# A change to a kernel

A Trainium2 kernel in Tile for eight cores. Each change is traced through the code before it is run; then its result is given, and at the end why.

## The inputs

From the reference program:

~~~python
kernel_name = 'mk_adj_resnorm_d2_adj_r2_97d3ad'
~~~

The reference program's inputs, by name, type and shape, before any split over the cores:

~~~text
x: bfloat16 [4096, 128]
adj: bfloat16 [4096, 4096]
L0_gnn_W_proj: bfloat16 [128, 128]
L0_gnn_b_proj: bfloat16 [128]
L0_gnn_W_gcn: bfloat16 [128, 128]
L0_gnn_b_gcn: bfloat16 [128]
L1_gnn_node_weight: bfloat16 [256, 128]
L1_gnn_node_bias: bfloat16 [128]
L1_gnn_edge_weight: bfloat16 [128, 128]
L1_gnn_edge_bias: bfloat16 [128]
~~~

## The kernel

This version passes the check below.

~~~python
import concourse.bass as bass
from concourse import mybir
from concourse.masks import make_identity
BF = mybir.dt.bfloat16
F32 = mybir.dt.float32
ALU = mybir.AluOpType
ACTF = mybir.ActivationFunctionType
ENG = mybir.EngineType
GROUPS = [list(range(8))]
EPS = 1e-5
TOP = 350
LIMIT = 350.0
def input_shard_spec():
    return {
        "adj": (("core_a", "core_b", "hbm"), None),
        "x": (("core_a", "core_b", "hbm"), None),
    }
def kernel(tc, ins, outs):
    nc = tc.nc
    adj, x, out = ins["adj"], ins["x"], outs[0]
    with (
        tc.sbuf_pool(name="big", bufs=1) as big,
        tc.sbuf_pool(name="const", bufs=1) as const,
        tc.sbuf_pool(name="work", bufs=2) as work,
        tc.psum_pool(name="pw", bufs=2) as pw,
    ):
        row = lambda v: v.rearrange("(a o) -> a o", a=1)
        at = [big.tile([128, 32, 256], BF, name=f"at{h}") for h in range(2)]
        pmt = [big.tile([128, 32 * 256 + 16 * h], BF, name=f"pm{h}") for h in range(2)]
        pm = [t[:, 0:8192].rearrange("p (k i) -> p k i", i=256) for t in pmt]
        nm = [big.tile([128, 32, 256], BF, name=f"nm{h}") for h in range(2)]
        nats = {0: big.tile([128, 4096], BF, name="nat0"), 1: big.tile([128, 4096], BF, name="nat1")}
        nats[2] = nats[0]
        xT = const.tile([128, 512], BF, name="xT")
        h2T = const.tile([128, 512], BF, name="h2T")
        Gm = const.tile([128, 4, 128], BF, name="Gm")
        G = big.tile([128, 8, 4, 128], BF, name="G")
        S = [big.tile([128, 32, 128], BF, name=f"S{q}") for q in range(2)] * 2
        wp = const.tile([128, 128], BF, name="wp")
        wg = const.tile([128, 128], BF, name="wg")
        bp = const.tile([128, 1], BF, name="bp")
        wr = const.tile([128, 3, 128], BF, name="wr")
        wl = const.tile([128, 3, 128], BF, name="wl")
        wd = const.tile([128, 5, 128], BF, name="wd")
        bg = const.tile([128, 128], BF, name="bg")
        bne = const.tile([128, 128], BF, name="bne")
        bnc = const.tile([128, 128], BF, name="bnc")
        diag = const.tile([128, 512], BF, name="diag")
        ones = const.tile([128, 128], BF, name="ones")
        ident = const.tile([128, 128], BF, name="ident")
        sel = const.tile([128, 2, 2, 128], BF, name="sel")
        xo = const.tile([128, 4, 128], BF, name="xo")
        mhalf = const.tile([128, 4], F32, name="mhalf")
        epst = const.tile([128, 1], F32, name="epst")
        warm = const.tile([128, 1], F32, name="warm")
        x1 = [const.tile([128, 128], BF, name=f"x1{q}") for q in range(4)]
        xp = [const.tile([128, 128], BF, name=f"xp{q}") for q in range(4)]
        every = [const.tile([128, 8, 128], BF, name=f"every{q}") for q in range(4)]
        def load_t(q):
            nc.sync.dma_start_transpose(
                out=at[q // 2][:, :, (q % 2) * 128:(q % 2 + 1) * 128],
                in_=adj[q * 128:(q + 1) * 128, :])
        def load_n(q, g):
            nc.sync.dma_start(out=nats[q][:, g * 1024:(g + 1) * 1024], in_=adj[q * 128:(q + 1) * 128, g * 1024:(g + 1) * 1024])
        def ln_a(src):
            st = work.tile([128, 6], F32, name="st")
            mv = work.tile([128, 2], F32, name="mv", bufs=4)
            ve = work.tile([128, 1], F32, name="ve")
            rs = work.tile([128, 1], F32, name="rs", bufs=4)
            nc.vector.bn_stats(st[:], src)
            nc.vector.bn_aggr(mv[:], st[:])
            nc.vector.tensor_scalar(ve[:], mv[:, 1:2], EPS, None, ALU.add)
            nc.gpsimd.tensor_tensor(rs[:], ve[:], mhalf[:, 0:1], ALU.pow)
            return mv, rs
        def u_piece(q, g):
            h, o = q // 2, (q % 2) * 128
            src = at[h][:, g * 8:g * 8 + 8, o:o + 128]
            r = work.tile([128, 8, 128], BF, name="r", bufs=2)
            u = work.tile([128, 8, 128], BF, name="u", bufs=4)
            nc.vector.tensor_scalar(r[:], src, 0.0, None, ALU.max)
            nc.vector.tensor_tensor(u[:], r[:], src, ALU.mult)
            nc.scalar.activation(S[q][:, g * 8:g * 8 + 8, :], u[:], ACTF.Tanh)
        l0 = {}
        def l0_mm(q, g):
            if g == 0:
                l0[q] = pw.tile([128, 512], F32, name="ps")
                nc.tensor.matmul(l0[q][:, :128], ones[:], bg[:], start=True, stop=False)
            for k in range(g * 8, g * 8 + 8):
                nc.tensor.matmul(l0[q][:, :128], S[q][:, k, :], G[:, k // 4, k % 4, :], start=False, stop=(k == 31))
        def l0_ln_a(q):
            ps = l0[q]
            y = work.tile([128, 128], F32, name="y", bufs=4)
            nc.vector.scalar_tensor_tensor(y[:], ps[:, :128], 0.0, xo[:, q, :], ALU.max, ALU.add)
            mv, rs = ln_a(y[:])
            return q, y, mv, rs
        def l0_ln_b(a):
            q, y, mv, rs = a
            nc.vector.tensor_scalar(xp[q][:, 1:128], y[:, 1:128], mv[:, 0:1], rs[:], ALU.subtract, ALU.mult)
            return lambda: nc.gpsimd.tensor_scalar(x1[q][:], y[:], mv[:, 0:1], rs[:], ALU.subtract, ALU.mult)
        def mask(eng, m, h, e):
            dst = (None, pm, nm)[m]
            v = lambda a: a[:].rearrange("p (r e) i -> p e r i", e=4)[:, e]
            if eng is nc.scalar:
                nc.scalar.activation(v(dst[h]), v(at[h]), ACTF.Sign)
            else:
                nc.vector.tensor_scalar(v(dst[h]), v(at[h]), 0.0, None, (ALU.is_gt, ALU.is_lt)[m - 1])
        def exchange(dst, src, pat):
            with tc.collective(replica_groups=GROUPS, shared_outs=[dst], sems=1) as cc:
                n = cc.remote_dma_broadcast_einops(dst, src, remote_sem=cc.sems[0], repeat=pat)
                cc.wait_inc(cc.sems[0], n, acquire=[dst])
        def evac(eng, dst, src):
            if eng is nc.scalar:
                nc.scalar.copy(dst, src)
            else:
                nc.vector.tensor_copy(dst, src)
        with tc.manual_schedule(engines={ENG.PE, ENG.DVE, ENG.Activation, ENG.SP}):
            with tc.psum_pool(name="pa", bufs=1, reuse_waits="tile") as pa:
                acc = [[pa.tile([128, 256], F32, name=f"acc{m}0")] for m in range(3)]
                mats = [at, pm, nm]
                def l1_mm(e, m, h, last=3):
                    for r in range(8):
                        nc.tensor.matmul(acc[m][h][:], every[e][:, r, :], mats[m][h][:, r * 4 + e, :],
                                         start=(e == 0 and r == 0), stop=(e == last and r == 7))
                nc.vector.memset(ones[:], 1.0)
                nc.vector.memset(epst[:], EPS)
                nc.sync.dma_start(out=xo[:], in_=x[:, :].rearrange("(t p) f -> p t f", p=128))
                nc.scalar.dma_start(out=wp[:], in_=ins["L0_gnn_W_proj"][:, :])
                nc.sync.dma_start(out=wg[:], in_=ins["L0_gnn_W_gcn"][:, :])
                make_identity(nc, ident[:])
                nc.gpsimd.dma_start(out=bp[:], in_=ins["L0_gnn_b_proj"].rearrange("(p a) -> p a", a=1))
                for g in range(4):
                    load_n(0, g)
                load_n(1, 0)
                nc.scalar.activation(warm[:], epst[:], ACTF.Tanh)
                nc.vector.memset(bg[:], 0.0)
                nc.vector.memset(mhalf[:], -0.5)
                for q in range(4):
                    nc.vector.memset(xp[q][:], 1.0)
                nc.vector.memset(bne[:], 0.0)
                nc.vector.memset(sel[:], 0.0)
                nc.gpsimd.dma_start(out=bg[0:1, :], in_=row(ins["L0_gnn_b_gcn"]))
                with tc.psum_pool(name="pe", bufs=1, reuse_waits="tile") as pe:
                    tps = {}
                    def tr(q, g):
                        tp = pe.tile([128, 8, 128], BF, name="tp", bufs=3)
                        for k in range(8):
                            kk = g * 8 + k
                            nc.tensor.transpose(tp[:, k, :], nats[q][:, kk * 128:(kk + 1) * 128], ident[:])
                        tps[q, g] = tp
                    def ev(eng, q, g):
                        o = (q % 2) * 128
                        evac(eng, at[q // 2][:, g * 8:(g + 1) * 8, o:o + 128], tps[q, g][:])
                    V, A = nc.vector, nc.scalar
                    def keep_warm(n):
                        for g in range(n):
                            nc.tensor.matmul(acc[2][0][:, 0:128], ones[:], ones[:], start=True, stop=True)
                    keep_warm(21)
                    tp = pe.tile([128, 8, 128], BF, name="tp", bufs=3)
                    for t in range(4):
                        nc.tensor.transpose(tp[:, t, :], xo[:, t, :], ident[:])
                    nc.vector.tensor_copy(xT[:], tp[:, 0:4, :].rearrange("p a b -> p (a b)"))
                    ps = pw.tile([128, 512], F32, name="ps")
                    nc.tensor.matmul(ps[:], wp[:], xT[:], start=True, stop=True)
                    nc.scalar.activation(h2T[:], ps[:], ACTF.Tanh, bias=bp[:])
                    tr(0, 0)
                    ev(V, 0, 0)
                    ps = pw.tile([128, 512], F32, name="ps")
                    for t in range(4):
                        nc.tensor.matmul(ps[:, t * 128:(t + 1) * 128], h2T[:, t * 128:(t + 1) * 128], wg[:], start=True, stop=True)
                    nc.scalar.copy(Gm[:].rearrange("p a b -> p (a b)"), ps[:])
                    exchange(G[:], Gm[:], "R p t o -> S p R t o")
                    tr(0, 1)
                    ev(A, 0, 1)
                    u_piece(0, 0)
                    nc.vector.memset(nats[1][:, 1024:1025], 0.0)
                    for g in (1, 2, 3):
                        load_n(1, g)
                    tr(0, 2)
                    tr(0, 3)
                    ev(V, 0, 2)
                    ev(A, 0, 3)
                    u_piece(0, 1)
                    u_piece(0, 2)
                    tr(1, 0)
                    u_piece(0, 3)
                    nc.vector.memset(nats[2][:, 0:1], 0.0)
                    for g in range(4):
                        load_n(2, g)
                    ev(V, 1, 0)
                    u_piece(1, 0)
                    keep_warm(10)
                    l0_mm(0, 0)
                    l0_mm(0, 1)
                    l0_mm(0, 2)
                    tr(1, 1)
                    l0_mm(0, 3)
                    ln0 = l0_ln_a(0)
                    ev(V, 1, 1)
                    tr(1, 2)
                    tr(1, 3)
                    fin0 = l0_ln_b(ln0)
                    ev(A, 1, 2)
                    ev(A, 1, 3)
                    u_piece(1, 1)
                    exchange(every[0][:], xp[0][:], "R p f -> S p R f")
                    load_t(3)
                    l0_mm(1, 0)
                    tr(2, 0)
                    tr(2, 1)
                    l1_mm(0, 0, 0)
                    l0_mm(1, 1)
                    tr(2, 2)
                    u_piece(1, 2)
                    u_piece(1, 3)
                    l0_mm(1, 2)
                    l0_mm(1, 3)
                    mask(V, 1, 0, 0)
                    mask(V, 2, 0, 0)
                    ev(V, 2, 0)
                    ev(A, 2, 1)
                    l1_mm(0, 1, 0)
                    tr(2, 3)
                    l1_mm(0, 2, 0)
                    ln1 = l0_ln_a(1)
                    ev(V, 2, 2)
                    ev(A, 2, 3)
                    mask(A, 2, 1, 0)
                    u_piece(2, 0)
                    mask(V, 1, 1, 0)
                    fin1 = l0_ln_b(ln1)
                    exchange(every[1][:], xp[1][:], "R p f -> S p R f")
                    nc.vector.memset(wr[:, 0, 0:1], 0.0)
                    nc.vector.memset(diag[:], 0.0)
                    u_piece(2, 1)
                with tc.psum_pool(name="pb", bufs=1, reuse_waits="tile") as pb:
                    for m in range(3):
                        acc[m].append(pb.tile([128, 256], F32, name=f"acc{m}1"))
                    for m in range(3):
                        l1_mm(0, m, 1)
                    mask(V, 1, 0, 1)
                    u_piece(2, 2)
                    u_piece(2, 3)
                    l1_mm(1, 0, 0)
                    l1_mm(1, 1, 0)
                    mask(V, 2, 0, 1)
                    for g in range(4):
                        l0_mm(2, g)
                    l1_mm(1, 2, 0)
                    mask(V, 1, 1, 1)
                    mask(A, 2, 1, 1)
                    for m in range(3):
                        l1_mm(1, m, 1)
                    u_piece(3, 0)
                    u_piece(3, 1)
                    ln2 = l0_ln_a(2)
                    u_piece(3, 2)
                    fin2 = l0_ln_b(ln2)
                    exchange(every[2][:], xp[2][:], "R p f -> S p R f")
                    u_piece(3, 3)
                    for g in range(4):
                        l0_mm(3, g)
                    mask(V, 1, 0, 2)
                    mask(V, 2, 0, 2)
                    mask(A, 2, 1, 2)
                    mask(V, 1, 0, 3)
                    ln3 = l0_ln_a(3)
                    mask(V, 2, 0, 3)
                    fin3 = l0_ln_b(ln3)
                    exchange(every[3][:], xp[3][:], "R p f -> S p R f")
                    for m in range(3):
                        l1_mm(2, m, 0)
                    l1_mm(2, 0, 1)
                    mask(A, 2, 1, 3)
                    fin0()
                    fin1()
                    fin2()
                    fin3()
                    pid = nc.gpsimd.partition_id()
                    nw, ew = ins["L1_gnn_node_weight"], ins["L1_gnn_edge_weight"]
                    nc.sync.dma_start(out=wr[:, 0, :], in_=ew[:, :])
                    nc.sync.dma_start(out=wr[:, 1:3, :], in_=nw.rearrange("(s p) o -> p s o", s=2))
                    nc.sync.dma_start(out=wl[:, 0, :], in_=ew[0:1, :].partition_broadcast(128))
                    for s in range(2):
                        nc.sync.dma_start(out=wl[:, 1 + s, :], in_=nw[s * 128:s * 128 + 1, :].partition_broadcast(128))
                    nc.sync.dma_start(out=bne[0:1, :], in_=row(ins["L1_gnn_node_bias"]))
                    nc.sync.dma_start(out=bne[1:2, :], in_=row(ins["L1_gnn_edge_bias"]))
                    flat = adj[:, :].flatten()
                    body = flat[bass.ds(pid * 512, 511 * 4097)].rearrange("(a b) -> a b", b=4097)[:, 0:1].rearrange("a b -> b a")
                    last = flat[bass.ds(pid * 512 + 511 * 4097, 1)].rearrange("(a b) -> a b", b=1)
                    with nc.allow_non_contiguous_dma(reason="diagonal"):
                        for r in range(2):
                            nc.gpsimd.dma_start(out=diag[r:r + 1, 0:511], in_=body)
                            nc.gpsimd.dma_start(out=diag[r:r + 1, 511:512], in_=last)
                    for s in range(2):
                        for t in range(2):
                            nc.vector.tensor_copy(sel[:, s, t, s * 64:(s + 1) * 64], ident[:].rearrange("p (c u) -> p u c", u=2)[:, t, :])
                    def center(dst, src, n):
                        nc.vector.tensor_reduce(wm[:, 0:n], src, op=ALU.add, axis=mybir.AxisListType.X)
                        for m in range(n):
                            nc.vector.scalar_tensor_tensor(dst[:, m, :], wm[:, m:m + 1].broadcast_to([128, 128]), -1.0 / 128, src[:, m, :], ALU.mult, ALU.add)
                    wm = const.tile([128, 4], F32, name="wm")
                    wf = const.tile([128, 4, 128], F32, name="wf")
                    nc.vector.tensor_tensor(wf[:, 0:3, :], wr[:], wl[:], ALU.subtract)
                    nc.vector.tensor_copy(wf[:, 3, :], bne[:])
                    center(wf, wf, 4)
                    nc.vector.tensor_copy(wd[:, 0:3, :], wf[:, 0:3, :])
                    nc.vector.tensor_tensor(wd[:, 3, :], wf[:, 1, :], wf[:, 2, :], ALU.add)
                    nc.vector.tensor_scalar(wd[:, 4, :], wf[:, 2, :], -1.0, None, ALU.mult)
                    nc.vector.tensor_copy(bnc[:], wf[:, 3, :])
                    mask(V, 1, 1, 2)
                    mask(V, 1, 1, 3)
                    allf = [const.tile([128, 8, 2, 128], BF, name=f"allf{h}") for h in range(2)]
                    nc.scalar.activation(warm[:], epst[:], ACTF.Sqrt)
                    xT3 = const.tile([128, 128], BF, name="xT3")
                    ym = const.tile([128, 128], BF, name="ym")
                    ya = const.tile([128, 8, 128], BF, name="ya")
                    flags = const.tile([1, 8, 2], BF, name="flags")
                    cnt = const.tile([1, 4], F32, name="cnt")
                    mine = const.tile([1, 2], BF, name="mine")
                    flag = const.tile([1, 1], mybir.dt.int32, name="flag")
                    ops, accs = {}, {}
                    with tc.collective(replica_groups=GROUPS, shared_outs=[a[:] for a in (*allf, flags, ya)], sems=3 + 4) as cc:
                        def bias(h, banks):
                            for t in range(2):
                                ops[h, t] = ps = banks[t][:, 0:128]
                                nc.tensor.matmul(ps, diag[:, h * 256:h * 256 + 256].rearrange("p (c u) -> p u c", u=2)[:, t, :], bnc[:], start=True, stop=False)
                                for s in range(2):
                                    nc.tensor.matmul(ps, sel[:, s, t, :], x1[h * 2 + s][:], start=False, stop=False)
                        def count(h):
                            nc.vector.tensor_reduce(cnt[:, h:h + 1], acc[1][h][0:1, :], op=ALU.max, axis=mybir.AxisListType.X)
                        def cp(eng, m, h):
                            if h not in accs:
                                accs[h] = work.tile([128, 3, 256], BF, name="accs")
                            evac(eng, accs[h][:, m, :], acc[m][h][:])
                        def proj(h, t, m, stop=None):
                            w = m if h == 0 or m == 0 else m + 2
                            nc.tensor.matmul(ops[h, t], accs[h][:, m, :].rearrange("p (c u) -> p u c", u=2)[:, t, :], wd[:, w, :], start=False, stop=(m == 2) if stop is None else stop)
                        def ln_out(cc, h, queues):
                            fin = work.tile([128, 2, 128], BF, name="fin")
                            sq = work.tile([128, 2, 128], BF, name="sq")
                            rs = work.tile([128, 2], F32, name="rs2")
                            for t in range(2):
                                nc.scalar.activation(sq[:, t, :], ops[h, t], ACTF.Square, accum_out=rs[:, t:t + 1])
                            nc.scalar.activation(rs[:], rs[:], ACTF.Sqrt, bias=epst[:], scale=1.0 / 128)
                            nc.vector.reciprocal(rs[:], rs[:])
                            nc.vector.tensor_scalar(fin[:, 0, :], ops[h, 0], rs[:, 0:1], None, ALU.mult)
                            nc.scalar.activation(fin[:, 1, :], ops[h, 1], ACTF.Copy, scale=rs[:, 1:2])
                            pieces = 1 if h == 0 else 4
                            n = 128 // pieces
                            for g in range(pieces):
                                sem, ps = cc.sems[h * (1 + g)], slice(g * n, g * n + n)
                                inc = cc.remote_dma_broadcast_einops(allf[h][ps], fin[ps], remote_sem=sem, repeat="R p t f -> S p R t f")
                                cc.wait_inc(sem, inc, acquire=[allf[h][ps]])
                            for g in range(pieces):
                                ps = slice(g * n, g * n + n)
                                queues[g % 2].dma_start(
                                    out=out[:, :].rearrange("(r h p t) f -> h p r (t f)", r=8, h=2, t=2)[h, ps],
                                    in_=allf[h][ps].rearrange("p r t f -> p r (t f)"))
                        ps = pw.tile([128, 1024], BF, name="ps")
                        nc.tensor.transpose(ps[:, 0:128], xp[3][:], ident[:])
                        nc.scalar.copy(xT3[:], ps[:, 0:128])
                        l1_mm(3, 1, 0)
                        l1_mm(3, 0, 0)
                        cp(A, 1, 0)
                        ps = pw.tile([128, 512], F32, name="ps")
                        nc.tensor.matmul(ps[:, 0:128], xT3[:], wd[:, 4, :], start=True, stop=True)
                        nc.scalar.copy(ym[:], ps[:, 0:128])
                        inc = cc.remote_dma_broadcast_einops(ya[:], ym[:], remote_sem=cc.sems[6], repeat="R p f -> S p R f")
                        cc.wait_inc(cc.sems[6], inc, acquire=[ya[:]])
                        l1_mm(3, 2, 0)
                        bias(0, [pw.tile([128, 512], F32, name="ps") for t in range(2)])
                        cp(V, 0, 0)
                        cp(V, 2, 0)
                        count(0)
                        l1_mm(2, 1, 1)
                        for t in range(2):
                            for m in (1, 0, 2):
                                proj(0, t, m)
                        ln_out(cc, 0, (nc.sync, nc.scalar))
                        l1_mm(2, 2, 1, 2)
                        cp(A, 2, 1)
                        l1_mm(3, 1, 1)
                        cp(A, 1, 1)
                        count(1)
                        nc.vector.tensor_scalar(mine[:], cnt[:, 0:2], LIMIT, None, ALU.is_gt)
                        inc = cc.remote_dma_broadcast_einops(flags[:], mine[:], remote_sem=cc.sems[5], repeat="R p f -> S p R f")
                        cc.wait_inc(cc.sems[5], inc, acquire=[flags[:]])
                        bias(1, [acc[0][0], acc[1][0]])
                        for t in range(2):
                            proj(1, t, 2, False)
                        l1_mm(3, 0, 1)
                        cp(V, 0, 1)
                        for t in range(2):
                            proj(1, t, 1, False)
                        def last(t, lo, hi):
                            for r in range(lo, hi):
                                nc.tensor.matmul(ops[1, t], mats[2][1][:, r * 4 + 3, :].rearrange("p (c u) -> p u c", u=2)[:, t, :], ya[:, r, :], start=False, stop=False)
                        last(0, 0, 8)
                        last(1, 0, 4)
                        proj(1, 0, 0, True)
                        last(1, 4, 8)
                        proj(1, 1, 0, True)
                        ln_out(cc, 1, (nc.sync, nc.scalar))
                        nc.vector.tensor_reduce(cnt[:, 2:3], flags[:].rearrange("p r f -> p (r f)"), op=ALU.max, axis=mybir.AxisListType.X)
                        nc.vector.tensor_copy(flag[:], cnt[:, 2:3])
                    over = nc.values_load(flag[0:1, 0:1], min_val=0, max_val=1)
                    with tc.If(over != 0):
                        filt, rem = pmt[0][:].bitcast(F32), pmt[1][:].bitcast(F32)
                        v8 = const.tile([128, 8], F32, name="v8")
                        nc.vector.memset(rem[:, 4096:4098], 2.0)
                        for q in range(4):
                            nc.gpsimd.dma_start(out=nats[0][:], in_=adj[q * 128:(q + 1) * 128, :])
                            nc.vector.tensor_scalar(rem[:, 0:4096], nats[0][:], 0.0, None, ALU.max)
                            nc.vector.tensor_tensor(rem[:, 0:4096], rem[:, 0:4096], nats[0][:], ALU.mult)
                            nc.scalar.activation(filt, rem[:, 0:4096], ACTF.Tanh)
                            nc.vector.tensor_copy(rem[:, 0:4096], filt)
                            nc.vector.memset(rem[:, 4096:4098], 2.0)
                            for i in range((TOP + 2) // 8):
                                nc.vector.max(v8[:], rem[:, 0:4098])
                                nc.vector.match_replace(rem[:, 0:4098], v8[:], rem[:, 0:4098], -1.0)
                            nc.vector.tensor_scalar(rem[:, 0:4096], rem[:, 0:4096], 0.0, None, ALU.max)
                            nc.vector.tensor_tensor(nats[1][:], filt, rem[:, 0:4096], ALU.subtract)
                            for g in range(4):
                                tp = pw.tile([128, 8, 128], BF, name="ps")
                                for k in range(8):
                                    kk = g * 8 + k
                                    nc.tensor.transpose(tp[:, k, :], nats[1][:, kk * 128:(kk + 1) * 128], ident[:])
                                nc.vector.tensor_copy(S[q][:, g * 8:(g + 1) * 8, :], tp[:])
                            for g in range(4):
                                l0_mm(q, g)
                            f = l0_ln_b(l0_ln_a(q))
                            f()
                            exchange(every[q][:], xp[q][:], "R p f -> S p R f")
                        for h in range(2):
                            for e in range(4):
                                mask(V, 1, h, e)
                        for h in range(2):
                            for m in range(3):
                                for e in range(4):
                                    l1_mm(e, m, h)
                        with tc.collective(replica_groups=GROUPS, shared_outs=[a[:] for a in allf], sems=1 + 4) as cc2:
                            for h in range(2):
                                accs[h] = work.tile([128, 3, 256], BF, name="accs")
                                for m in range(3):
                                    cp(V, m, h)
                                bias(h, [pw.tile([128, 512], F32, name="ps") for t in range(2)])
                                for t in range(2):
                                    for m in range(3):
                                        proj(h, t, m)
                                ln_out(cc2, h, (nc.gpsimd, nc.gpsimd))
~~~

## The check

Each version is built for the chip and then run in the instruction-level simulator with its race detector on. The run must end, and the outputs must be finite and agree with the reference within bounds. A version can fail by a data race, a semaphore race, a deadlock, NaN or inf, wrong values, a read of memory that it has not written, or a refusal by the build. The simulator fills memory that was never written with NaN and refuses most reads of bytes that still belong to an earlier tile. Tile gives a tile its slot at its first write; tiles of one tag take their slots in the order in which the code first writes them, while other ready work may be reordered; a deadlock over slots is found when the kernel is built.

## Change 1, to the kernel above

~~~diff
--- before.py
+++ after.py
@@ -81,12 +81,13 @@
             nc.vector.tensor_tensor(u[:], r[:], src, ALU.mult)
             nc.scalar.activation(S[q][:, g * 8:g * 8 + 8, :], u[:], ACTF.Tanh)
         l0 = {}
-        def l0_mm(q, g):
-            if g == 0:
+        def l0_mm(q, g, ts=(0, 1, 2, 3)):
+            if q not in l0:
                 l0[q] = pw.tile([128, 512], F32, name="ps")
                 nc.tensor.matmul(l0[q][:, :128], ones[:], bg[:], start=True, stop=False)
             for k in range(g * 8, g * 8 + 8):
-                nc.tensor.matmul(l0[q][:, :128], S[q][:, k, :], G[:, k // 4, k % 4, :], start=False, stop=(k == 31))
+                if k % 4 in ts:
+                    nc.tensor.matmul(l0[q][:, :128], S[q][:, k, :], G[:, k // 4, k % 4, :], start=False, stop=(k == 31))
         def l0_ln_a(q):
             ps = l0[q]
             y = work.tile([128, 128], F32, name="y", bufs=4)
@@ -112,14 +113,15 @@
             if eng is nc.scalar:
                 nc.scalar.copy(dst, src)
             else:
-                nc.vector.tensor_copy(dst, src)
+                eng.tensor_copy(dst, src)
         with tc.manual_schedule(engines={ENG.PE, ENG.DVE, ENG.Activation, ENG.SP}):
             with tc.psum_pool(name="pa", bufs=1, reuse_waits="tile") as pa:
-                acc = [[pa.tile([128, 256], F32, name=f"acc{m}0")] for m in range(3)]
+                bank = [pa.tile([128, 512], F32, name=f"acc{m}0") for m in range(3)]
+                acc = [[b[:, 0:256]] for b in bank]
                 mats = [at, pm, nm]
                 def l1_mm(e, m, h, last=3):
                     for r in range(8):
-                        nc.tensor.matmul(acc[m][h][:], every[e][:, r, :], mats[m][h][:, r * 4 + e, :],
+                        nc.tensor.matmul(acc[m][h], every[e][:, r, :], mats[m][h][:, r * 4 + e, :],
                                          start=(e == 0 and r == 0), stop=(e == last and r == 7))
                 nc.vector.memset(ones[:], 1.0)
                 nc.vector.memset(epst[:], EPS)
@@ -141,8 +143,12 @@
                 nc.gpsimd.dma_start(out=bg[0:1, :], in_=row(ins["L0_gnn_b_gcn"]))
                 with tc.psum_pool(name="pe", bufs=1, reuse_waits="tile") as pe:
                     tps = {}
+                    spare = {(0, 3): 0, (1, 0): 1}
                     def tr(q, g):
-                        tp = pe.tile([128, 8, 128], BF, name="tp", bufs=3)
+                        if (q, g) in spare:
+                            tp = bank[spare[q, g]][:].bitcast(BF).rearrange("p (k i) -> p k i", i=128)
+                        else:
+                            tp = pe.tile([128, 8, 128], BF, name="tp", bufs=3)
                         for k in range(8):
                             kk = g * 8 + k
                             nc.tensor.transpose(tp[:, k, :], nats[q][:, kk * 128:(kk + 1) * 128], ident[:])
@@ -150,7 +156,20 @@
                     def ev(eng, q, g):
                         o = (q % 2) * 128
                         evac(eng, at[q // 2][:, g * 8:(g + 1) * 8, o:o + 128], tps[q, g][:])
-                    V, A = nc.vector, nc.scalar
+                    V, A, P = nc.vector, nc.scalar, nc.gpsimd
+                    def r_psum(eng, q, g):
+                        rr[q, g] = r = work.tile([128, 8, 128], BF, name="rp", bufs=2)
+                        if eng is nc.scalar:
+                            nc.scalar.activation(r[:], tps[q, g][:], ACTF.Relu)
+                        else:
+                            eng.tensor_scalar(r[:], tps[q, g][:], 0.0, None, ALU.max)
+                    def u_psum(q, g, eng=nc.vector):
+                        if (q, g) not in rr:
+                            r_psum(V, q, g)
+                        u = work.tile([128, 8, 128], BF, name="u", bufs=4)
+                        eng.tensor_tensor(u[:], rr[q, g][:], rr[q, g][:], ALU.mult)
+                        return lambda: nc.scalar.activation(S[q][:, g * 8:g * 8 + 8, :], u[:], ACTF.Tanh)
+                    rr = {}
                     def keep_warm(n):
                         for g in range(n):
                             nc.tensor.matmul(acc[2][0][:, 0:128], ones[:], ones[:], start=True, stop=True)
@@ -163,47 +182,52 @@
                     nc.tensor.matmul(ps[:], wp[:], xT[:], start=True, stop=True)
                     nc.scalar.activation(h2T[:], ps[:], ACTF.Tanh, bias=bp[:])
                     tr(0, 0)
-                    ev(V, 0, 0)
                     ps = pw.tile([128, 512], F32, name="ps")
                     for t in range(4):
                         nc.tensor.matmul(ps[:, t * 128:(t + 1) * 128], h2T[:, t * 128:(t + 1) * 128], wg[:], start=True, stop=True)
                     nc.scalar.copy(Gm[:].rearrange("p a b -> p (a b)"), ps[:])
-                    exchange(G[:], Gm[:], "R p t o -> S p R t o")
+                    for t in (0, 2):
+                        exchange(G[:, :, t:t + 2, :], Gm[:, t:t + 2, :], "R p t o -> S p R t o")
                     tr(0, 1)
-                    ev(A, 0, 1)
-                    u_piece(0, 0)
+                    tr(0, 2)
+                    tr(0, 3)
+                    u_psum(0, 0)()
+                    s01 = u_psum(0, 1, P)
+                    ev(A, 0, 0)
+                    u_psum(0, 2)()
+                    s01()
                     nc.vector.memset(nats[1][:, 1024:1025], 0.0)
                     for g in (1, 2, 3):
                         load_n(1, g)
-                    tr(0, 2)
-                    tr(0, 3)
-                    ev(V, 0, 2)
-                    ev(A, 0, 3)
-                    u_piece(0, 1)
-                    u_piece(0, 2)
+                    u_psum(0, 3)()
+                    nc.vector.memset(nats[2][:, 0:1], 0.0)
+                    for g in (0, 1):
+                        load_n(2, g)
+                    ev(V, 0, 3)
+                    ev(A, 0, 1)
                     tr(1, 0)
-                    u_piece(0, 3)
-                    nc.vector.memset(nats[2][:, 0:1], 0.0)
-                    for g in range(4):
-                        load_n(2, g)
-                    ev(V, 1, 0)
-                    u_piece(1, 0)
+                    u_psum(1, 0)()
                     keep_warm(10)
-                    l0_mm(0, 0)
-                    l0_mm(0, 1)
-                    l0_mm(0, 2)
-                    tr(1, 1)
+                    for ts in ((0, 1), (2, 3)):
+                        for g in range(3):
+                            l0_mm(0, g, ts)
                     l0_mm(0, 3)
                     ln0 = l0_ln_a(0)
-                    ev(V, 1, 1)
+                    tr(1, 1)
+                    ev(V, 0, 2)
                     tr(1, 2)
                     tr(1, 3)
                     fin0 = l0_ln_b(ln0)
+                    exchange(every[0][:], xp[0][:], "R p f -> S p R f")
+                    nc.vector.memset(nats[2][:, 2048:2049], 0.0)
+                    for g in (2, 3):
+                        load_n(2, g)
+                    load_t(3)
+                    ev(V, 1, 1)
+                    ev(A, 1, 0)
                     ev(A, 1, 2)
                     ev(A, 1, 3)
                     u_piece(1, 1)
-                    exchange(every[0][:], xp[0][:], "R p f -> S p R f")
-                    load_t(3)
                     l0_mm(1, 0)
                     tr(2, 0)
                     tr(2, 1)
@@ -234,7 +258,7 @@
                     u_piece(2, 1)
                 with tc.psum_pool(name="pb", bufs=1, reuse_waits="tile") as pb:
                     for m in range(3):
-                        acc[m].append(pb.tile([128, 256], F32, name=f"acc{m}1"))
+                        acc[m].append(pb.tile([128, 256], F32, name=f"acc{m}1")[:])
                     for m in range(3):
                         l1_mm(0, m, 1)
                     mask(V, 1, 0, 1)
@@ -331,7 +355,7 @@
                         def cp(eng, m, h):
                             if h not in accs:
                                 accs[h] = work.tile([128, 3, 256], BF, name="accs")
-                            evac(eng, accs[h][:, m, :], acc[m][h][:])
+                            evac(eng, accs[h][:, m, :], acc[m][h])
                         def proj(h, t, m, stop=None):
                             w = m if h == 0 or m == 0 else m + 2
                             nc.tensor.matmul(ops[h, t], accs[h][:, m, :].rearrange("p (c u) -> p u c", u=2)[:, t, :], wd[:, w, :], start=False, stop=(m == 2) if stop is None else stop)
@@ -426,6 +450,7 @@
                                     kk = g * 8 + k
                                     nc.tensor.transpose(tp[:, k, :], nats[1][:, kk * 128:(kk + 1) * 128], ident[:])
                                 nc.vector.tensor_copy(S[q][:, g * 8:(g + 1) * 8, :], tp[:])
+                            l0.pop(q, None)
                             for g in range(4):
                                 l0_mm(q, g)
                             f = l0_ln_b(l0_ln_a(q))
~~~

### Trace

1. Hunks in order.
   - `l0_mm` gains `ts`, and its tile creation is keyed on `q not in l0` (tag `ps`, pool `pw`).
   - `evac` calls `eng.tensor_copy`.
   - `acc{m}0` grows to [128,512] F32 and `acc[m][0]` becomes an AP. `l1_mm` drops `[:]`.
   - `tr` sends (0,3) to `bank[0]` and (1,0) to `bank[1]`, as BF views.
   - `r_psum`/`u_psum` are new: tag `rp`, 2 slots; tag `u`; one multiply on GpSimd.
   - The prologue is reordered, the G exchange is split in two, `load_n(2, ·)` is split in two and `u_piece(0,*)`, `u_piece(1,0)` are replaced.
   - `acc{m}1` is appended as an AP; `cp` follows.
   - The fallback pops `l0`.

2. `l0_mm` by hand. For q=0, the first call is g=0, ts=(0,1): `l0[0]` is created, the bias matmul has start=True, then k=0,1,4,5. g=1 gives 8,9,12,13 and g=2 gives 16,17,20,21. The second pass gives 2,3,6,7 up to 22,23. `l0_mm(0, 3)` gives 24..31, with stop at 31. Each of the 32 k values appears once, with one start. For q=1..3 the default `ts` takes all k, and g=0 comes first. In the fallback, would `q not in l0` skip the new tile? `l0.pop(q, None)` precedes the loop, so it is created again.

3. PSUM space. `pw` 2 banks, `pa` 3, `pe` 3: eight. A [128,256] F32 tile was already padded to a bank, and 512 F32 is exactly 2 KiB, so nothing grows. `pb` takes 3 after `pe` closes, as before.

4. The views. `bank[0][:].bitcast(BF)` is 1024 BF elements, rearranged to 8×128. Transpose outputs are BF from BF `nats`, with runs of 128 elements starting on 256-byte boundaries. The Trainium skill's PSUM page says a 2-byte transpose writes pairs as words and lands right where runs are even, unit-step and word-aligned; these are. `tps[q, g][:]` on an AP is the same form as `a[:]` on `pm`, itself a rearranged AP.

5. Does the transpose in banks 0 and 1 harm accumulation? Transposes clear the bank's bits; no group is open there yet. The first `l1_mm(0, 0, 0)` and `l1_mm(0, 1, 0)` carry start=True at r=0 and overwrite columns 0:256. Columns 256:512 are never read as F32, since `acc[m][0]` is `b[:, 0:256]`. `keep_warm` uses bank 2 only. Stale contents close here.

6. Are the transposed data read before being overwritten? Bank 0 readers: `u_psum(0, 3)` and `ev(V, 0, 3)`, both traced before `l1_mm(0, 0, 0)`. Bank 1 readers: `u_psum(1, 0)` (Vector) and `ev(A, 1, 0)`, both traced before `l1_mm(0, 1, 0)`. They are accesses of the same tile, so write-after-read edges are generated.

7. Bank conflict: `tps[0,0]`, `tps[0,1]` and `tps[1,0]` are now read by both Vector and Scalar, and reads against reads do collide. Tile serialises any pair of two engines on one bank within a tensor. The existing `count(0)` and `cp(A, 1, 0)` are such a pair on `acc[1][0]`. Vector and Scalar reads of different tiles that are live at the same time fall in different banks. Closed by that tracker.

8. `tp` slots, 3. xT takes 0, (0,0) 1, (0,1) 2, (0,2) 0 after the xT copy. (1,1) needs (0,0) released: readers `u_psum(0,0)` and `ev(A,0,0)`. (1,2) needs (0,1): `ev(A,0,1)`. (1,3) needs (0,2): `ev(V, 0, 2)`. Vector order there: `l0_ln_a(0)`, `ev(V,0,2)`, `l0_ln_b`. `l0_ln_a(0)` waits for `l0_mm(0,3)`, earlier on TensorE than `tr(1,1)`. So TensorE at `tr(1,3)` waits on Vector, which waits only on finished TensorE work. (2,0), (2,1) and (2,2) take the slots freed by `ev(V,1,1)`, `ev(A,1,2)` and `ev(A,1,3)`, and (2,3) one freed by `ev(V,2,0)` or `ev(A,2,1)`. None of these evacuations needs a later TensorE instruction: `ev(V,2,0)` follows masks of `at[0]` chunk 0, complete by then. No cycle.

9. `rp` slots, 2: (0,0), (0,1), (0,2), (0,3), (1,0). (0,2) reuses (0,0), read by Vector. (0,3) may reuse (0,1), read by the GpSimd multiply, and then Vector waits for GpSimd. Can GpSimd be stuck ahead of it? At most on the G exchanges, which need every core's `Gm`; `Gm` needs `wp`, `xT`, `h2T`, `wg` and a Scalar copy issued before any tanh. No path returns to this Vector wait, so it is delay only.

10. `u` slots, 4: (0,0) to (0,3), then (1,0) waits for tanh(0,0), and `u_piece(1,1)` for tanh(0,2). Scalar order: tanh00, ev00, tanh02, tanh01 (`s01()`), tanh03, ev01, tanh10, ev10. tanh01 waits for GpSimd as in step 9. Each lambda holds its own local `u`. Acyclic.

11. Operand legality. The GpSimd multiply takes two SBUF BF inputs and an SBUF output; no PSUM. `r_psum` has one PSUM input on Vector with SBUF output. Value: relu(x)·relu(x) equals relu(x)·x. `evac` receives only Vector or Scalar.

12. Coverage of `at`: q=0 g0 A, g1 A, g2 V, g3 V; q=1 g0 A, g1 V, g2 A, g3 A. All written before `u_piece(1,1..3)`, `mask` and `l1_mm`. `S[0]` pieces 0..3 and `S[1]` piece 0 come from the five `u_psum` calls.

13. `nats[2]` is `nats[0]`. `load_n(2, 0..1)` and later `(2, 2..3)` come after `tr(0,·)` in trace, so write-after-read edges hold; the memsets at columns 0 and 2048 only pace the loads and are overwritten. `tr(2,2)` needs loads that precede `load_t(3)` on the queue, so a wait in `load_t(3)` for the exchange does not block them.

14. G split: t=0 writes `G[:, :, 0:2, :]`, t=2 writes `G[:, :, 2:4, :]`, from matching `Gm` slices. Shapes [128,2,128] to [128,8,2,128] fit "R p t o -> S p R t o". Disjoint bytes, each collective with its own `sems=1` and full wait with `acquire=[dst]`. All four t are filled, and matmuls at k%4 in (0,1) depend on the first. Is a strided slice accepted as a shared output? The library lines are left out; the address is the same on every core, and nothing printed forbids it.

15. `load_t(3)` against remote traffic: the skill's hang page demands crossbar transposes be kept apart from remote writes. It still follows `exchange(every[0])` and precedes `exchange(every[1])`, and Tile serialises transposes against remote sends. The additional G exchange lies earlier, and every[0] depends on G.

16. SBUF growth is `rp`: 2×2048 B = 4 KiB. Sum: `big` 139296, `const` about 34112, `work` about 24000 with `rp`; near 197400 B against about 212992 B. It fits.

17. Weighing: no fault was established. The riskiest new access is the transpose into accumulator banks 0 and 1 through BF views; it closes on start=True at `e == 0 and r == 0` and the tile's read-before-write edges. The residual doubt is the strided shared output of the split exchange. The forecast is that the version passes.

Verdict before the run: it passes the check (chance of passing: 79 in 100).

### Result

The version passed the check.

## Why change 1 passed

A near version deadlocked:

~~~text
concourse.bass_interp.DeadlockException: Deadlock detected!
Tile ps_606 (needed by I-607, InstMatmult from kernel.py::87) is waiting for a slot of tag 'ps' (without tag= or offset=, a tile's tag is its name) of pool 'pw' (bufs=2); all of that tag's slots are held by ps_318, ps_408.
If the tiles on a line above must be live at the same time, raise bufs= for their tag or give some of them another tag.
Core 0, ins I-608, InstMatmult from kernel.py::90 deadlocked waiting for instruction I-607, InstMatmult from kernel.py::87 to start in instruction I-608
[cut]
~~~

From that version to this one:

~~~diff
--- before.py
+++ after.py
@@ -115,5 +115,5 @@
             else:
                 eng.tensor_copy(dst, src)
-        with tc.manual_schedule(engines={ENG.PE, ENG.Pool, ENG.DVE, ENG.Activation, ENG.SP}):
+        with tc.manual_schedule(engines={ENG.PE, ENG.DVE, ENG.Activation, ENG.SP}):
             with tc.psum_pool(name="pa", bufs=1, reuse_waits="tile") as pa:
                 bank = [pa.tile([128, 512], F32, name=f"acc{m}0") for m in range(3)]
@@ -451,4 +451,5 @@
                                     nc.tensor.transpose(tp[:, k, :], nats[1][:, kk * 128:(kk + 1) * 128], ident[:])
                                 nc.vector.tensor_copy(S[q][:, g * 8:(g + 1) * 8, :], tp[:])
+                            l0.pop(q, None)
                             for g in range(4):
                                 l0_mm(q, g)
~~~

The fragile place is the new test `if q not in l0:`. The old `if g == 0:` took a fresh `ps` tile on every `l0_mm(q, 0)`, the fallback's included. With the new test, the fallback under `tc.If(over != 0)` would find `l0[q]` from the main path and write that old tile again. A tile is released only after all its accessors (the Tile rule), so `l0[0]` would hold its slot until the fallback.

The near version shows this. It lacks `l0.pop(q, None)`. It also lists `ENG.Pool` in `manual_schedule`, but no GpSimd instruction reads or writes a `ps` tile, so that line does not lengthen the life of one. Its message says `ps_606`, needed by I-607, waits for a slot of tag `ps` in pool `pw` (bufs=2), with both slots held by `ps_318` and `ps_408`. Counted from the diff header, `kernel.py::87` is the bias matmul beside `l0[q] = pw.tile(...)`. In that version the line runs only on the main path, because the fallback finds every key, and the two earlier `ps` tiles end at Scalar reads that wait for nothing later. By elimination `ps_318` and `ps_408` are `l0[0]` and `l0[1]`, and `ps_606` is `l0[2]`: the first two stay live to the fallback, which lies behind the third. The message does not name q.

In the passing version `l0.pop(q, None)` stands before the fallback's loop over `g`. A fresh tile is made there, and each main-path tile ends at `l0_ln_a(q)`. The kernel before the change was protected by `if g == 0:`. The near version got no program.

The trace in hindsight. The forecast was right. Step 2 met the deciding line, `l0.pop(q, None)`, but only as "so it is created again". It did not say that the pop also ends the old tile's life, without which two slots of `ps` stay held. Step 17 ranked another access as riskiest.

Step 9 is false in "At most". In the code's order GpSimd also has the `bp` and `bg` loads before that multiply, the latter behind `memset(bg[:], 0.0)`. The words "a Scalar copy issued before any tanh" are false too: the `warm` and `h2T` activations are both `Tanh` and come before the `Gm` copy, which precedes the tanh pieces that fill `S`. The conclusion of delay only survives.

Step 14 rested on left-out library lines. The pass settles that the strided shared output is accepted. Transposes beside remote writes on a chip, step 15, remain not run.

To carry over. When a tile's creation moves from a fixed loop index to a "not yet in the dictionary" test, check every later reuse of that key, conditional fallbacks included. A stale entry keeps its slot until that use, and with `bufs=2` two such entries block the third tile.
